# A change to a kernel

A Trainium2 kernel in raw Bass. Each change is traced through the code before it is run; then its result is given, and at the end why.

## The inputs

From the reference program:

~~~python
kernel_name = 'mk_adaln_ffn_d1_seqx_r2_412dc3'
~~~

The reference program's inputs, by name, type and shape:

~~~text
x: float32 [32, 128, 512]
itok_B_0_63: int32 [32]
L0_cond_W: float32 [64, 512, 512]
L0_cond_b: float32 [64, 512]
L0_ffn_w_gate: float32 [1536, 512]
L0_ffn_w_up: float32 [1536, 512]
L0_ffn_w_down: float32 [512, 1536]
~~~

## The kernel

This version passes the check below. Parts that the changes do not touch are left out, as marked.

~~~python
from contextlib import ExitStack
import concourse.bass as bass
from concourse import mybir
B, S, H = 32, 128, 512
CATS = 64
INNER = 1536
BLOCK = 32
P = 128
CHUNK = 512
CHUNKS = B * S // CHUNK
BPC = CHUNK // S
KH = H // P
NT = INNER // P
ROW = NT * CHUNK
PIECE_TILES = 3
PIECE = PIECE_TILES * CHUNK
Q = NT // PIECE_TILES
PIECES = Q * CHUNKS
WCOLS = INNER * H // P
WBLOCKS = WCOLS // BLOCK
TILE_BLOCKS = 512 // BLOCK
SLICES = 3
WSLICES = WCOLS // 512
# ... lines 24 to 26 left out
RING = 4
SPILLED = 19
KEPT = PIECES - SPILLED
AHEAD = 6
PASS2 = {5: (0, 0, 3, 4), 6: (4, 4, 4, 4), 7: (4, 4, 1, 0)}
MSLOTS = 4
# ... lines 33 to 38 stand in the diff
EVEN_AT, ODD_AT = 21, 22
WARM = 11
ACT_QMAX = 32767.0
W_QMAX = 7.0
# ... lines 43 to 46 left out
def adaln_ffn(nc, x, cats, cond_w, cond_b, w_gate, w_up, w_down, out):
# ... lines 48 to 50 left out
    gate_dram = nc.dram_tensor("gate_scratch", (PIECES, P, PIECE), f32, kind="Internal").ap()
    up_dram = nc.dram_tensor("up_scratch", (PIECES, P, PIECE), f32, kind="Internal").ap()
    prod_dram = nc.dram_tensor("product_scratch", (SPILLED, P, PIECE), f32, kind="Internal").ap()
    ctx = ExitStack()
    with ctx:
        arena = ctx.enter_context(nc.sbuf_tensor("arena", [P, 207 * 1024], mybir.dt.uint8))
        base = nc.sbuf_base - 207 * 1024
        def place(name, offset, shape, dt):
            return nc.alloc_sbuf_tensor_at(name, [P] + shape, dt, offset=base + offset)
        K = 1024
        wt_gate = place("wt_gate", 0, [2, KH, INNER], f16)
        prod_ring = place("prod_ring", 0, [RING, PIECE], f32)
        prod_kept = place("prod_kept", 24 * K, [KEPT - 2 * RING, PIECE], f32)
        cond_head = place("cond_head", 24 * K, [CHUNKS - 1, KH, CHUNK], f32)
        xq_head = place("xq_head", 24 * K, [CHUNKS - 1, KH, 2, CHUNK], f16)
        bias_rows = place("bias_rows", 80 * K, [H], f32)
# ... lines 67 to 72 left out
        code = place("code", 80 * K, [2, PIECE], i16)
        sigq = place("sigq", 86 * K, [PIECE], u16)
        cmag = place("cmag", 89 * K, [2, PIECE], i16)
        act_codes = place("act_codes", 0, [PIECES, PIECE], i16)
        wt_up = place("wt_up", 96 * K, [2, KH, INNER], f16)
        wt_down = place("wt_down", 120 * K, [2, NT, H], f16)
        w_ring = place("w_ring", 96 * K, [BPC, KH, H], f32)
        x_ring = place("x_ring", 128 * K, [BPC, H], f32)
        xt = place("xt", 136 * K, [2, KH, S], f32)
        R = 144 * K
        wf = place("wf", R, [WSLICES, 512], f32)
        wparts = place("wparts", R + 24 * K, [WSLICES, 2, 512], f16)
        stage = place("stage", R + 36 * K, [2, PIECE_TILES, CHUNK], f32)
        gate_ring = place("gate_ring", R, [RING, PIECE], f32)
        sig = place("sig", R + 24 * K, [2, PIECE], f32)
        back_ring = place("back_ring", R, [AHEAD, PIECE], f32)
        cond_last = place("cond_last", R + 48 * K, [1, KH, CHUNK], f32)
        xq_last = place("xq_last", R + 48 * K, [1, KH, 2, CHUNK], f16)
        up_ring = place("up_ring", R, [AHEAD, PIECE], f32)
        up_extra = place("up_extra", R + 48 * K, [1, PIECE], f32)
        umag = place("umag", 96 * K, [MSLOTS, PIECE], i16)
        junk = place("junk", 108 * K, [2, PIECE], bf16)
        o_even = place("o_even", 96 * K, [Q, 2, PIECE_TILES, CHUNK], f16)
        o_odd_head = place("o_odd_head", R + 44 * K, [Q // 2, 2, PIECE_TILES, CHUNK], f16)
        o_odd_tail = place("o_odd_tail", 0, [Q // 2, 2, PIECE_TILES, CHUNK], f16)
        gate_odd = place("gate_odd", R, [PIECE], f32)
        ocode = place("ocode", R + 6 * K, [2, PIECE], i16)
        sgn = place("sgn", R + 12 * K, [2, PIECE], i16)
# ... lines 101 to 106 stand in the diff
        ident32 = place("ident32", C + 4608, [P], f32)
        ident16 = place("ident16", C + 5120, [P], f16)
        bias = place("bias", C + 5376, [B, KH], f32)
        cat_f = place("cat_f", C + 5888, [B], f32)
        cat_row = place("cat_row", C + 6016, [B], i32)
# ... lines 112 to 118 left out
        cat_id = place("cat_id", C + 7008, [B], i32)
        assert C + 7136 <= 207 * K
        def cond_chunk_at(i):
            last = isinstance(i, int) and i == CHUNKS - 1
            return cond_last[:, 0:1, :, :] if last else cond_head[:, bass.ds(i, 1), :, :]
        def xq_at(i, part):
            last = isinstance(i, int) and i == CHUNKS - 1
            return xq_last[:, 0:1, :, part, :] if last else xq_head[:, bass.ds(i, 1), :, part, :]
# ... lines 127 to 153 left out
        def o_slot(h, q):
            if h == 0:
                return o_even[:, q, :, :, :]
            return o_odd_head[:, q, :, :, :] if q < Q // 2 else o_odd_tail[:, q - Q // 2, :, :, :]
# ... lines 158 to 163 left out
        def due(count, at, of):
            return -(-(at + 1) * count // of) + -at * count // of
# ... lines 166 to 169 left out
        psum = [ctx.enter_context(nc.psum_tensor(f"bank{n}", [P, CHUNK], f32)) for n in range(6)]
        wt_bank = ctx.enter_context(nc.psum_tensor("wt_bank", [P, 2, KH, P], f16))
        bias_bank = ctx.enter_context(nc.psum_tensor("bias_bank", [P, 512], f32))
        def up_bank(i, n):
            if isinstance(i, int) and i == 2 * CHUNKS - 1 and n >= BANKS:
# ... lines 175 to 179 left out
        def down_bank(h, r):
            if h == 0:
                return psum[r][:, :]
            if r < 2:
                return psum[BPC + r][:, :]
            if r == 2:
                return wt_bank[:, :, :, :].rearrange("p h k n -> p (h k n)").bitcast(f32)
            return bias_bank[:, :]
        TURN_BANKS = (wt_bank, bias_bank, psum[5], psum[4], psum[3], psum[2])
        def turn_bank(n):
            bank = TURN_BANKS[n if n < len(TURN_BANKS) else n % 2]
            if bank is wt_bank:
                return wt_bank[:, :, :, :]
# ... lines 193 to 199 stand in the diff
        x_in = [sem(f"x_in{n}") for n in range(BPC)]
        ident_made, kx_made, spare_made = sem("ident_made"), sem("kx_made"), sem("spare_made")
        onehot_made, bias_summed, bias_ready = sem("onehot_made"), sem("bias_summed"), sem("bias_ready")
        x_turned, x_copied = sem("x_turned"), sem("x_copied")
# ... lines 204 to 208 left out
        wt_ready = [sem(f"wt_ready{n}") for n in range(SLICES)]
# ... lines 210 to 227 left out
        up_again_in = [sem(f"up_again_in{n}") for n in range(2)]
        gate_again_in = [sem(f"gate_again_in{n}") for n in range(2)]
        sgn_made, signed_made = sem("sgn_made"), sem("signed_made")
        ucode_made, prod_used = sem("ucode_made"), sem("prod_used")
# ... lines 232 to 237 stand in the diff
        third_high, third_ready = sem("third_high"), sem("third_ready")
        head_signs, head_codes = sem("head_signs"), sem("head_codes")
        part_max, all_max = sem("part_max"), sem("all_max")
        scalar_step, scale_ready = sem("scalar_step"), sem("scale_ready")
        pm = [scalar_column() for _ in range(8)]
        am = [scalar_column() for _ in range(8)]
        (WG, COND, WU, WD, GATE, ACTV, UP, PROD) = range(8)
# ... lines 245 to 249 left out
        c_o, s_o, k_o, k_y = (scalar_column() for _ in range(4))
# ... lines 251 to 253 left out
        x_flat = x
        wg_view = w_gate.rearrange("(n p) h -> p n h", p=P)
        wu_view = w_up.rearrange("(n p) h -> p n h", p=P)
        wd_view = w_down.rearrange("(m p) i -> p m i", p=P)
        wf_down = wf[:, :, :].rearrange("p (m j) c -> p m (j c)", m=KH)
        def piece_rows(dram, n):
            return dram[bass.ds(n, 1), :, :].rearrange("a p n -> (a p) n")
        def held(eng, value):
            if not isinstance(value, int):
# ... lines 263 to 266 left out
        def _(sp):
            def load_x_batch(i, r, first):
                b = BPC * i + r
                if not first:
                    turned = held(sp, b - BPC + 1)
                    sp.wait_ge(idx_in, 16)
                    sp.wait_ge(x_turned, turned)
                sp.dma_start(x_ring[:, r, :],
                             x_flat[bass.ds(b, 1), :, :].rearrange("a s d -> (a s) d")).then_inc(x_in[r], 16)
            def load_w_batch(i, r, first):
                b = BPC * i + r
                cat = sp.value_load(cat_id[0:1, bass.ds(b, 1)], min_val=0, max_val=CATS - 1)
                sp.wait_ge(idx_in, 16)
# ... lines 280 to 287 left out
            sp.dma_start(cat_id[0:1, :], cats.rearrange("(a n) -> a n", a=1)).then_inc(idx_in, 16)
            for r in range(2):
                load_x_batch(0, r, True)
            sp.wait_ge(idx_in, 16)
            for r in range(BPC):
# ... lines 293 to 309 stand in the diff
                sp.wait_ge(idx_in, 16)
                sp.wait_ge(wdown_maxed, m + 1)
                sp.dma_start(wd_tile[:, :], wd_view[:, bass.ds(m, 1), :].rearrange("p a i -> p (a i)"))\
                    .then_inc(wdown_tile_in, 16)
            sp.wait_ge(w_low, 2 * WSLICES)
            for m in range(KH):
                sp.dma_start(wf_down[:, m, :], wd_view[:, m, :]).then_inc(wdown_in[m], 16)
            def load_gate(j):
                n = gate_piece(j)
                sp.wait_ge(stage_out[n % Q % 2], stored(n, 0))
# ... lines 320 to 323 left out
            sp.wait_ge(w_low, 3 * WSLICES)
# ... lines 325 to 338 left out
            def load_up(p):
# ... lines 340 to 344 left out
                else:
                    sp.wait_ge(tile_done, 2 * NT * CHUNKS)
                sp.wait_ge(stage_out[n % Q % 2], stored(n, 1))
# ... lines 348 to 353 left out
            def load_x(b, r):
                sp.dma_start(x_res[:, r % 2, :], x_flat[bass.ds(b, 1), :, :].rearrange("a s d -> (a s) d"))\
# ... lines 356 to 358 left out
            for q, at in ((0, EVEN_AT), (1, ODD_AT)):
                sp.wait_ge(umag_made, max_of(at) + 1)
                load_gate_again(q, q)
                load_up(LOADED - 2 + q)
            sp.wait_ge(tile_copied, 2 * NT * CHUNKS)
# ... lines 364 to 371 left out
            for n in range(Q + 1):
                sp.wait_ge(umag_made, PIECES - 1 if n == 0 else PIECES)
                sp.wait_ge(ucode_made, n + 1)
                sp.wait_ge(sgn_made, n + 1)
                load_again(n + 2, n)
            for n in range(Q + 1, 2 * Q + 1):
                sp.wait_ge(ucode_made, n + 1)
# ... lines 379 to 385 stand in the diff
                        sp.wait_ge(ucode_made, used)
                        sp.wait_ge(sgn_made, used)
                        load_again(Q * i + 2 * Q + r + 3, r + 1)
                    made = held(sp, BPC * i + r + 1)
                    sp.wait_ge(idx_in, 16)
# ... lines 391 to 405 stand in the diff
                pool.wait_ge(part_max, which + 1)
                nc.gpsimd.partition_all_reduce(am[which], pm[which], P, RMAX).then_inc(all_max, 1)
            for which in range(PROD + 1):
                over_partitions(which)
        @block.scalar
        def _(act):
            act.dma_start(cat_row[0:CATS, :], cats.rearrange("(a n) -> a n", a=1).to_broadcast([CATS, B]))\
                .then_inc(bias_in, 16)
            act.dma_start(bias_rows[0:CATS, :], cond_b).then_inc(bias_in, 16)
# ... lines 415 to 421 left out
            def high_part(w, n, slot, used):
                act.wait_ge(w_stepped, WSLICES * w + n + 1)
                if used:
                    act.wait_ge(wt_ready[slot], used)
                nc.scalar.activation(wparts[:, bass.ds(slot, 1), 0, :].rearrange("p a c -> p (a c)"),
                                     wf[:, bass.ds(n, 1), :].rearrange("p a c -> p (a c)"),
                                     ACT.Copy, scale=w_mul[w]).then_inc(w_high, 1)
            def copy_wt(n):
                act.wait_ge(w_turned, n + 1)
                nc.scalar.activation(wt_gate[:, :, :, n * P:(n + 1) * P], turn_bank(n), ACT.Copy).then_inc(w_copied, 1)
            def turn_wt(w, it, j):
                n = WSLICES * w + SLICES * it + j
# ... lines 434 to 440 left out
            def cond_chunk(i, first, weights=None):
                for r in range(BPC):
                    copy_xt(i, r, first)
                    if weights == 1 and r == 1:
                        act.wait_ge(wscale_ready, 1)
                    if weights is not None and r >= weights:
                        high_part(0, BPC * (i - 4) + r - 1, BPC * (i - 4) + r - 1, 0)
# ... lines 448 to 465 left out
            def copy_tile(i, n, first, dram, side):
                q, t = n // PIECE_TILES, NT * i + n
                done = 16 * (Q // 2) * i + 16 * (q // 2)
                if n % PIECE_TILES == 0 and (not first or q >= 2):
                    act.wait_ge(stage_out[q % 2], done)
                    act.wait_ge(piece_maxed, Q * i + q - 1)
# ... lines 472 to 540 left out
            def up_magnitude(k):
# ... lines 542 to 549 left out
                if LOADED <= k < LOADED + 2:
                    if k == LOADED:
                        act.wait_ge(tile_copied, 2 * NT * CHUNKS)
# ... lines 553 to 559 left out
            def first_up_codes(cols, signs, codes):
                nc.scalar.activation(sgn[:, 0, cols], gate_again(0)[:, cols], ACT.Sign).then_inc(signs, 1)
                nc.scalar.activation(ocode[:, 0, cols], up_again(0)[:, cols], ACT.Copy, scale=k_u).then_inc(codes, 1)
            def up_codes(i, first):
                for q in range(1 if first else 0, Q):
                    act.wait_ge(gate_again_in[q % 2], 32 * i + (16 if q < 2 else 32))
                    if not first or q >= 2:
                        act.wait_ge(signed_made, Q * i + q - 1)
                    nc.scalar.activation(sgn[:, q % 2, :], gate_again(q), ACT.Sign).then_inc(sgn_made, 1)
                    if not first or q >= 2:
                        act.wait_ge(up_again_in[q % 2], 32 * i + (0 if q < 2 else 16))
                    if not first or q >= 2:
                        act.wait_ge(o_ready, Q * i + q - 1)
# ... lines 573 to 583 left out
            first_up_codes(TAIL, sgn_made, ucode_made)
            act.wait_ge(umag_made, PIECES)
            up_codes(0, True)
            with act.Fori(1, CHUNKS) as i:
                up_codes(i, False)
        @block.tensor
        def _(pe):
            def spare_matmuls(count):
# ... lines 592 to 598 stand in the diff
                pe.wait_ge(x_in[r], 16 * i + 16)
                if not first or r >= 2:
                    pe.wait_ge(x_copied, b - 1)
                by_part = x_ring[:, r, :].rearrange("s (p k) -> s k p", k=KH)
                for k in range(KH):
                    mm = nc.tensor.transpose(psum[4 + r % 2][:, k * S:(k + 1) * S], by_part[:, k, :], ident32[:, :])
                mm.then_inc(x_turned, 1)
            def cond_matmul(i, r, first, last=False, between=None):
# ... lines 607 to 611 left out
                if last:
                    pe.wait_ge(cond_copied, B - BPC + 1)
                for m in range(KH):
                    bank = psum[0] if last and m < KH // 2 else psum[r]
                    for k in range(KH):
                        mm = nc.tensor.matmul(bank[:, m * S:(m + 1) * S], w_ring[:, r, k, m * P:(m + 1) * P],
                                              xt[:, r % 2, k, :], start=(k == 0), stop=(k == KH - 1))
                    if last and m == KH // 2 - 1:
                        mm.then_inc(last_half_done, 1)
                    if between and m == KH // 2 - 1:
                        between()
                mm.then_inc(cond_done, 1)
            def cond_halves(r, between):
                pe.wait_ge(x_copied, r + 1)
                for ks in (range(KH // 2), range(KH // 2, KH)):
                    if ks.start and between:
                        between()
                    pe.wait_ge(w_in[r] if ks.start else w_head_in[r], 16)
# ... lines 630 to 637 stand in the diff
                mm.then_inc(cond_done, 1)
            def turn_w(n):
                pe.wait_ge(w_low, n + 1)
                if n >= len(TURN_BANKS):
                    pe.wait_ge(w_copied, n - 5 if n < len(TURN_BANKS) + 2 else n - 1)
                elif TURN_BANKS[n] is psum[3]:
                    pe.wait_ge(cond_copied, B)
                elif TURN_BANKS[n] is psum[2]:
                    pe.wait_ge(cond_copied, B - 1)
                elif TURN_BANKS[n] is psum[4] or TURN_BANKS[n] is psum[5]:
                    pe.wait_ge(x_copied, B)
                for h in range(2):
                    for k in range(KH):
                        mm = nc.tensor.transpose(turn_bank(n)[:, h, k, :], wparts[:, n, h, k * P:(k + 1) * P], ident16[:, :])
                mm.then_inc(w_turned, 1)
            def sum_bias_and_turn():
                pe.wait_ge(onehot_made, 1)
                for m in range(KH):
                    mm = nc.tensor.matmul(bias_bank[:, m * B:(m + 1) * B], bias_rows[0:CATS, m * P:(m + 1) * P],
                                          onehot[0:CATS, :], start=True, stop=True)
# ... lines 658 to 664 stand in the diff
                cond_matmul(0, 3, True, False, lambda: turn_x(1, 0, False))
            def cond_chunk(i, first, last):
                for r in range(BPC):
                    if r < BPC - 1:
                        turn_x(i, r + 1, first)
                    elif not last:
# ... lines 671 to 677 stand in the diff
                cond_chunk(i, False, False)
            cond_chunk(CHUNKS - 1, False, True)
            def tile_matmul(i, c, n, wt, first):
                t = NT * i + n
                bank = up_bank(i, n)
                if isinstance(i, int) and i == 2 * CHUNKS - 1 and n >= BANKS:
# ... lines 684 to 687 left out
                for k in range(KH):
                    if first and n == 0:
                        pe.wait_ge(xq_ready, k + 1)
                    w_hi, w_lo = (wt[:, h, k, n * P:(n + 1) * P] for h in range(2))
                    x_hi, x_lo = (xq_at(c, h)[:, :, k, :].rearrange("p a s -> p (a s)") for h in range(2))
                    nc.tensor.matmul(bank, w_hi, x_hi, start=(k == 0), stop=False)
                    nc.tensor.matmul(bank, w_hi, x_lo, start=False, stop=False)
                    mm = nc.tensor.matmul(bank, w_lo, x_hi, start=False, stop=(k == KH - 1))
                mm.then_inc(tile_done, 1)
            def gate_chunk(i):
                first = isinstance(i, int) and i == 0
                if not first:
                    pe.wait_ge(xq_ready, KH + i)
                for n in range(NT):
# ... lines 702 to 704 left out
                    if first and n < WSLICES - TURNED:
# ... lines 706 to 720 left out
            def down_tile(h, q, r, t):
                k, bank = PIECE_TILES * q + t, down_bank(h, r)
                o_hi, o_lo = (o_slot(h, q)[:, part, t, r * P:(r + 1) * P] for part in range(2))
                nc.tensor.matmul(bank, o_hi, wt_down[:, 0, k, :], start=(k == 0), stop=False)
                nc.tensor.matmul(bank, o_hi, wt_down[:, 1, k, :], start=False, stop=False)
                return nc.tensor.matmul(bank, o_lo, wt_down[:, 0, k, :], start=False, stop=(k == NT - 1))
            def piece_by_thirds(q):
                for t in range(PIECE_TILES):
                    last = t == PIECE_TILES - 1
                    k, count = PIECE_TILES * q + t, q + 1 if last else (PIECE_TILES - 1) * q + t + 1
                    pe.wait_ge(ohigh_made if last else third_high, count)
                    for r in range(BPC):
                        o_hi = o_slot(0, q)[:, 0, t, r * P:(r + 1) * P]
                        for part in range(2):
                            nc.tensor.matmul(down_bank(0, r), o_hi, wt_down[:, part, k, :],
                                             start=(k == 0 and part == 0), stop=False)
                    pe.wait_ge(o_ready if last else third_ready, count)
                    for r in range(BPC):
                        o_lo = o_slot(0, q)[:, 1, t, r * P:(r + 1) * P]
                        mm = nc.tensor.matmul(down_bank(0, r), o_lo, wt_down[:, 0, k, :], start=False, stop=False)
                mm.then_inc(piece_used, 1)
            def down_quarter(i, h, q, first):
                pe.wait_ge(o_ready, Q * i + q + 1)
                for r in range(BPC):
                    if q == 0 and not first:
                        pe.wait_ge(y_made, BPC * (i - 2) + r + 1)
                    for t in range(PIECE_TILES):
                        mm = down_tile(h, q, r, t)
                    if q == Q - 1:
# ... lines 750 to 755 stand in the diff
            pe.wait_ge(max_used, PIECES - 1)
            for n in range(WARM):
                nc.tensor.matmul(down_bank(1, 1), wt_down[:, 0, n, 0:P], wt_down[:, 0, n, :], start=True, stop=True)
            for h in range(2):
                for q in range(Q):
                    if h == 0 and q < 2:
# ... lines 762 to 771 stand in the diff
            def link(ins):
                steps[0] += 1
                ins.then_inc(scalar_step, 1)
                dve.wait_ge(scalar_step, steps[0])
# ... lines 776 to 779 left out
            for n in (1, 2, 4, 8, 16):
                link(V.tensor_scalar(ramp[:, n:2 * n], ramp[:, 0:n], float(n), None, ALU.add))
            link(V.transpose(ramp_turned[:, :], ramp[:, :]))
            for g in range(P // 32):
                mine = slice(32 * g, 32 * g + 32)
                done = V.tensor_scalar(ident32[mine, mine], ramp[mine, :], ramp_turned[mine, 0:1], None, ALU.is_equal)
                if g < P // 32 - 1:
# ... lines 787 to 789 left out
            for g in range(CATS // 32):
                mine = slice(32 * g, 32 * g + 32)
                link(V.tensor_scalar(part_f[mine, :], ramp_turned[mine, 0:1], 32.0 * g, None, ALU.add))
            V.tensor_copy(ident16[:, :], ident32[:, :]).then_inc(ident_made, 1)
            dve.wait_ge(bias_in, 32)
# ... lines 795 to 797 left out
            def weight_steps(w, which):
                link(V.tensor_scalar(wstep[:, w, :], wstep[:, w, :], 1.0 / W_QMAX, TINY, ALU.mult, ALU.max))
                link(V.reciprocal(wrecip[:, w, :], wstep[:, w, :]))
                V.tensor_reduce(pm[which], wstep[:, w, :], AX.X, ALU.max).then_inc(part_max, 1)
            def weight_scale(w, which):
                dve.wait_ge(all_max, which + 1)
                mul_i, div_i, e_i = (a.bitcast(i32) for a in (w_mul[w], w_div[w], tmp[1]))
                link(V.tensor_scalar(tmp[0], am[which], W_QMAX, None, ALU.mult))
                link(V.tensor_scalar(e_i, tmp[0].bitcast(i32), 23, None, ALU.logical_shift_right))
                link(V.tensor_scalar(tmp[2].bitcast(i32), e_i, -1.0, 268.0, ALU.mult, ALU.add))
                link(V.tensor_scalar(mul_i, tmp[2].bitcast(i32), 23, None, ALU.logical_shift_left))
                link(V.tensor_scalar(tmp[2].bitcast(i32), e_i, 14.0, None, ALU.subtract))
                steps[0] += 1
                V.tensor_scalar(div_i, tmp[2].bitcast(i32), 23, None, ALU.logical_shift_left).then_inc(scalar_step, 1)
                dve.wait_ge(scalar_step, steps[0])
                V.tensor_copy(tmp[0], am[which]).then_inc(wscale_ready, 1)
            def blocks(a, w, n):
                return a[:, w, bass.ds(n * TILE_BLOCKS, TILE_BLOCKS)].unsqueeze(2).to_broadcast([P, TILE_BLOCKS, BLOCK])
            def quantise_slice(w, n):
                count = WSLICES * w + n + 1
                flat = wf[:, bass.ds(n, 1), :].rearrange("p a c -> p (a c)")
                by_block = wf[:, bass.ds(n, 1), :].rearrange("p a (g e) -> p (a g) e", e=BLOCK)
                V.tensor_tensor(by_block, by_block, blocks(wrecip, w, n), ALU.mult).then_inc(w_scaled, 1)
                dve.wait_ge(w_scaled, count)
                V.tensor_scalar(flat, flat, ROUND, ROUND, ALU.add, ALU.subtract).then_inc(w_rounded, 1)
                dve.wait_ge(w_rounded, count)
                V.tensor_tensor(by_block, by_block, blocks(wstep, w, n), ALU.mult).then_inc(w_stepped, 1)
            def low_part(w, n, slot):
                dve.wait_ge(w_high, WSLICES * w + n + 1)
                dve.wait_ge(w_stepped, WSLICES * w + n + 1)
                high, low = (wparts[:, bass.ds(slot, 1), h, :].rearrange("p a c -> p (a c)") for h in range(2))
                V.scalar_tensor_tensor(out=low, in0=wf[:, bass.ds(n, 1), :].rearrange("p a c -> p (a c)"),
                                       scalar=w_mul[w], in1=high, op0=ALU.mult, op1=ALU.subtract).then_inc(w_low, 1)
            def add_bias(i, r):
                b = BPC * i + r
                dve.wait_ge(cond_done, b + 1)
                if isinstance(i, int) and b < HALVED:
# ... lines 835 to 841 stand in the diff
                V.tensor_tensor(cond_chunk_at(i)[:, :, :, r * S:(r + 1) * S].rearrange("p a k s -> p (a k) s"),
                                psum[r][:, :].rearrange("p (k s) -> p k s", k=KH),
                                bias[:, bass.ds(b, 1), :].rearrange("p a k -> p (a k)").unsqueeze(2).to_broadcast([P, KH, S]),
                                ALU.add).then_inc(cond_copied, 1)
            def cond_chunk(i, weights=None, between=None):
                for r in range(BPC):
                    if weights is not None:
                        n = BPC * (i - 4) + r
                        quantise_slice(0, n)
                        if r >= weights:
                            low_part(0, n - 2, n - 2)
                    add_bias(i, r)
                    if between:
                        between(r)
                dve.wait_ge(cond_copied, BPC * i + BPC)
                V.tensor_reduce(cond_max[:, bass.ds(i, 1)],
                                cond_chunk_at(i).rearrange("p a k s -> p (a k s)"),
                                AX.X, ALU.max, apply_absolute_value=True)
            dve.wait_ge(bias_summed, 1)
            V.tensor_copy(bias[:, :, :], bias_bank[:, 0:KH * B].rearrange("p (k b) -> p b k", k=KH)).then_inc(bias_ready, 1)
# ... lines 862 to 884 stand in the diff
                link(V.tensor_reduce(cond_max[:, at:at + 1], cond_last[:, 0, ks, cols], AX.XY, ALU.max,
                                     apply_absolute_value=True))
            old = (BPC - 1) * S
            for r in range(BPC - 1):
                if r < 2:
                    low_part(0, WSLICES - 2 + r, WSLICES - 2 + r)
                add_bias(CHUNKS - 1, r)
            dve.wait_ge(cond_copied, B - 1)
            last_max(CHUNKS - 1, slice(0, old))
            for half in range(2):
                ks = slice(half * KH // 2, (half + 1) * KH // 2)
                if half == 0:
                    dve.wait_ge(last_half_done, 1)
                else:
                    dve.wait_ge(cond_done, B)
                V.tensor_tensor(cond_last[:, 0, ks, old:CHUNK],
                                psum[half * (BPC - 1)][:, ks.start * S:ks.stop * S].rearrange("p (k s) -> p k s", s=S),
                                bias[:, B - 1, ks].unsqueeze(2).to_broadcast([P, KH // 2, S]),
                                ALU.add).then_inc(cond_copied if half else last_half_copied, 1)
                if half == 0:
                    dve.wait_ge(last_half_copied, 1)
                else:
                    dve.wait_ge(cond_copied, B)
                last_max(CHUNKS + half, slice(old, CHUNK), ks)
            V.tensor_reduce(pm[COND], cond_max[:, :], AX.X, ALU.max).then_inc(part_max, 1)
            dve.wait_ge(all_max, COND + 1)
            link(V.tensor_scalar(s_x, am[COND], 1.0 / ACT_QMAX, TINY, ALU.mult, ALU.max))
            V.reciprocal(k_x, s_x).then_inc(kx_made, 1)
            dve.wait_ge(kx_made, 1)
            def split_codes(i, k=None):
# ... lines 915 to 918 left out
                V.tensor_scalar(high, code, ROUND32, ROUND32, ALU.add, ALU.subtract).then_inc(xhigh_made, 1)
# ... lines 920 to 922 left out
            def x_codes(i):
                whole = cond_chunk_at(i).rearrange("p a k s -> p (a k s)")
                V.tensor_scalar(xcode[:, :], whole, k_x, None, ALU.mult).then_inc(xcode_made, 1)
                dve.wait_ge(xcode_made, i + 1)
                split_codes(i)
            def piece_max(i, q, side):
                dve.wait_ge(tile_copied, NT * (CHUNKS * side + i) + PIECE_TILES * (q + 1))
                V.tensor_reduce(tile_max[:, side, bass.ds(Q * i + q, 1)], stage[:, q % 2, :, :].rearrange("p t c -> p (t c)"),
                                AX.X, ALU.max, apply_absolute_value=True).then_inc(piece_maxed, 1)
            def last_piece_max(side):
                for n, (a, b) in enumerate(((0, PIECE_TILES - 1), (PIECE_TILES - 1, PIECE_TILES))):
                    if n and side:
                        dve.wait_ge(tile_done, 2 * NT * CHUNKS)
                        part = up_bank(2 * CHUNKS - 1, NT - 1)
                    else:
                        dve.wait_ge(tile_copied, NT * CHUNKS * (side + 1) - PIECE_TILES + b)
                        part = stage[:, 1, a:b, :].rearrange("p t c -> p (t c)")
# ... lines 940 to 947 left out
            def gate_chunk(i, w):
                it = i if w == 1 else i - 4
                last = isinstance(i, int) and i == CHUNKS - 1
# ... lines 951 to 979 left out
            V.tensor_scalar(xcode[:, 0:CHUNK], cond_head[:, 0, 0, :], k_x, None, ALU.mult).then_inc(xcode_made, 1)
# ... lines 981 to 987 left out
            dve.wait_ge(wup_in, 16)
# ... lines 989 to 1025 left out
            def code_magnitude(j):
# ... lines 1027 to 1029 left out
                V.tensor_scalar(cmag[:, j % 2, :], code[:, j % 2, :], -1.0, None, ALU.mult).then_inc(neg_made, 1)
                dve.wait_ge(neg_made, mags_to(j))
                V.tensor_tensor(cmag[:, j % 2, :], code[:, j % 2, :], cmag[:, j % 2, :], ALU.max).then_inc(mag_vector, 1)
            def max_step(j):
# ... lines 1034 to 1044 left out
                if SPILLED + RING <= j < PIECES - RING:
                    at = j - SPILLED - RING
                    dve.wait_ge(tile_done, NT * (CHUNKS + -(-(6 * at + 6) // 8)))
                V.tensor_tensor_reduce(product_at(j), cmag[:, j % 2, :], sigq[:, :], 1.0, 0.0, ALU.mult, ALU.max,
                                       p_max[:, j:j + 1]).then_inc(product_made, 1)
            def act_step(m):
                n = gate_piece((SPILLED + m) % PIECES)
                used = -(-(3 * (n + 1) - 24) // 8)
                if used > 0 and 3 * n < 80:
                    dve.wait_ge(tile_done, NT * (CHUNKS + min(used, CHUNKS - 1)))
# ... lines 1055 to 1062 left out
                V.tensor_scalar(act_piece(n), src, k_p, None, ALU.mult).then_inc(act_made, 1)
# ... lines 1064 to 1095 left out
            def product_max(k):
# ... lines 1097 to 1099 left out
                V.tensor_tensor_reduce(junk[:, k % 2, :], act_piece(max_piece(k)), umag[:, k % MSLOTS, :], 1.0, 0.0,
                                       ALU.mult, ALU.max, o_max[:, k:k + 1]).then_inc(max_used, 1)
# ... lines 1102 to 1106 left out
            def signed_up(i, q):
                dve.wait_ge(ucode_made, Q * i + q + 1)
                dve.wait_ge(sgn_made, Q * i + q + 1)
                V.tensor_tensor(ocode[:, q % 2, :], ocode[:, q % 2, :], sgn[:, q % 2, :], ALU.mult).then_inc(signed_made, 1)
            def signed_third(q, t):
                cols, last = slice(t * CHUNK, (t + 1) * CHUNK), t == PIECE_TILES - 1
                dve.wait_ge(head_codes if q == 0 and t == 0 else ucode_made, q + 1)
                dve.wait_ge(head_signs if q == 0 and t == 0 else sgn_made, q + 1)
                V.tensor_tensor(ocode[:, q, cols], ocode[:, q, cols], sgn[:, q, cols], ALU.mult)\
                    .then_inc(signed_made if last else third_signed, 1)
            step_from_max(PROD, o_max[:, :], c_o, s_o, k_o, lambda: signed_third(0, 0))
            dve.wait_ge(scale_ready, R_PROD)
            def codes_by_thirds(q):
                for t in range(PIECE_TILES):
                    cols, last = slice(t * CHUNK, (t + 1) * CHUNK), t == PIECE_TILES - 1
# ... lines 1122 to 1125 left out
                    dve.wait_ge(signed_made if last else third_signed, count)
                    V.scalar_tensor_tensor(out=ocode[:, q, cols], in0=act_codes[:, q, cols], scalar=k_o,
                                           in1=ocode[:, q, cols], op0=ALU.mult, op1=ALU.mult)\
                        .then_inc(prod_used if last else third_coded, 1)
                    dve.wait_ge(prod_used if last else third_coded, count)
                    V.tensor_scalar(high, ocode[:, q, cols], ROUND32, ROUND32, ALU.add, ALU.subtract)\
                        .then_inc(ohigh_made if last else third_high, 1)
                    dve.wait_ge(ohigh_made if last else third_high, count)
                    V.tensor_tensor(low, ocode[:, q, cols], high, ALU.subtract)\
                        .then_inc(o_ready if last else third_ready, 1)
            def product_codes(i, q, h, first, last=False):
# ... lines 1137 to 1139 left out
                V.scalar_tensor_tensor(out=ocode[:, q % 2, :], in0=act_piece(n), scalar=k_o, in1=ocode[:, q % 2, :],
                                       op0=ALU.mult, op1=ALU.mult).then_inc(prod_used, 1)
                dve.wait_ge(prod_used, n + 1)
                if not first and q < Q - 1:
                    dve.wait_ge(piece_used, (Q - 1) * (i - 2) + q + 1)
                elif not first:
                    dve.wait_ge(out_done, BPC * (i - 1))
# ... lines 1147 to 1149 left out
                V.tensor_tensor(low, ocode[:, q % 2, :], high, ALU.subtract).then_inc(o_ready, 1)
                if not (last and q == Q - 1):
                    signed_up(i + (q + 1) // Q, (q + 1) % Q)
            def finish_tile(i, r, h, first):
                dve.wait_ge(out_done, BPC * i + r + 1)
                dve.wait_ge(xres_in[r % 2], 32 * i + (16 if r < 2 else 32))
                if not first or r >= 2:
                    dve.wait_ge(y_out_done[r % 2], 32 * i + (0 if r < 2 else 16))
                V.scalar_tensor_tensor(out=y_out[:, r % 2, :], in0=down_bank(h, r), scalar=k_y, in1=x_res[:, r % 2, :],
                                       op0=ALU.mult, op1=ALU.add).then_inc(y_made, 1)
            for h in range(2):
                for q in range(Q):
                    if h == 0 and q < 2:
                        codes_by_thirds(q)
                        if q:
                            signed_up(0, q + 1)
                            link(V.tensor_scalar(s_o, capped, c_o, None, ALU.mult))
                            V.tensor_scalar(k_y, s_o, w_div[2], None, ALU.mult).then_inc(ky_made, 1)
# ... lines 1168 to 1172 left out
            def down_pair(pair, first, last):
                for h in range(2):
                    i = 2 * pair + h
                    for q in range(Q):
                        product_codes(i, q, h, False, last and h == 1)
                        finish_tile(i - 2, q, h, first and h == 0)
            down_pair(1, True, False)
# ... lines 1180 to 1188 stand in the diff
    import numpy as _np
    import concourse.bacc as _bacc
    from concourse import mybir as _mybir
    from concourse.bass_utils import run_bass_kernel_spmd as _run
# ... lines 1193 to 1198 left out
    for i, (shape, dtype) in enumerate(_OUTS):
# ... lines 1200 to 1205 left out
~~~

## The check

Each version is built for the chip and then run in the instruction-level simulator with its race detector on. The run must end, and the outputs must be finite and agree with the reference within bounds. A version can fail by a data race, a semaphore race, a deadlock, NaN or inf, wrong values, a read of memory that it has not written, or a refusal by the build. The simulator fills memory that was never written with NaN and refuses most reads of bytes that still belong to an earlier tile.

## Change 1, to the kernel above

~~~diff
--- before.py
+++ after.py
@@ -33,6 +33,7 @@
 ACT_MAG = 3
 TURNED = 7
 HALVED = 2
+GATE_AT = 6
 LOCAL = 4
 LOADED = PIECES - LOCAL
 UP_SLOTS = (5, 0, 1, 2, 3, 4, 6, 5, 0, 1, 2, 3, 4, 6, 5, 0, 1, 2, 3, 4, 6, 5, 0, 1, 2, 6, 3, 4)
@@ -101,6 +102,8 @@
         gate_even = place("gate_even", R + 30 * K, [PIECE], f32)
         x_res = place("x_res", R + 36 * K, [2, H], f32)
         y_out = place("y_out", R + 40 * K, [2, H], f32)
+        x_tail = place("x_tail", R + 30 * K, [2, H], f32)
+        y_tail = place("y_tail", R, [2, H], f32)
         C = R + 56 * K
         wstep = place("wstep", C, [3, WBLOCKS], f32)
         wrecip = place("wrecip", C + 2304, [3, WBLOCKS], f32)
@@ -193,7 +196,8 @@
             return bank[:, :].bitcast(f16).rearrange("p (h k n) -> p h k n", h=2, k=KH)
         def sem(name):
             return ctx.enter_context(nc.semaphore(name))
-        idx_in, bias_in, wgate_in, wup_in = sem("idx_in"), sem("bias_in"), sem("wgate_in"), sem("wup_in")
+        idx_in, bias_in, wup_in = sem("idx_in"), sem("bias_in"), sem("wup_in")
+        wgate_in = [sem(f"wgate_in{m}") for m in range(KH)]
         w_in = [sem(f"w_in{n}") for n in range(BPC)]
         w_head_in = [sem(f"w_head_in{n}") for n in range(HALVED)]
         halves_copied = sem("halves_copied")
@@ -232,6 +236,9 @@
         ocode_made, ohigh_made, o_ready = sem("ocode_made"), sem("ohigh_made"), sem("o_ready")
         xres_in = [sem(f"xres_in{n}") for n in range(2)]
         y_out_done = [sem(f"y_out_done{n}") for n in range(2)]
+        xtail_in, ytail_made = sem("xtail_in"), sem("ytail_made")
+        ytail_out = [sem(f"ytail_out{n}") for n in range(3)]
+        left_done, right_done = sem("left_done"), sem("right_done")
         ky_made = sem("ky_made")
         out_done, y_made, piece_used = sem("out_done"), sem("y_made"), sem("piece_used")
         third_signed, third_coded = sem("third_signed"), sem("third_coded")
@@ -293,17 +300,17 @@
                 load_w_batch(0, r, True)
                 if 1 <= r < BPC - 1:
                     load_x_batch(0, r + 1, True)
-            def load_chunk(i, gate_parts):
+            def load_chunk(i):
                 for r in range(BPC):
                     load_x_batch(i, r, False)
                     load_w_batch(i, r, False)
-                    if r in gate_parts:
-                        at = SLICES * gate_parts[r]
-                        sp.dma_start(wf[:, at:at + SLICES, :], wg_view[:, at:at + SLICES, :]).then_inc(wgate_in, 16)
-            load_chunk(1, {3: 0})
-            load_chunk(2, {0: 1, 1: 2, 3: 3})
-            with sp.Fori(3, CHUNKS) as i:
-                load_chunk(i, {})
+                    if isinstance(i, int) and 0 <= BPC * i + r - GATE_AT < WSLICES:
+                        n = BPC * i + r - GATE_AT
+                        sp.dma_start(wf[:, n, :], wg_view[:, n, :]).then_inc(wgate_in[n // SLICES], 16)
+            for i in range(1, 5):
+                load_chunk(i)
+            with sp.Fori(5, CHUNKS) as i:
+                load_chunk(i)
             sp.wait_ge(w_low, WSLICES)
             sp.dma_start(wf[:, :, :], wu_view).then_inc(wup_in, 16)
             with sp.Fori(0, KH) as m:
@@ -379,7 +386,7 @@
                 sp.wait_ge(sgn_made, n + 1)
                 load_again(n + 2, n)
             def finish_chunk(i, pairs_left, last):
-                for r in range(BPC):
+                for r in range(BPC // 2 if last else BPC):
                     if r < pairs_left:
                         used = held(sp, Q * i + 2 * Q + r + 2)
                         sp.wait_ge(idx_in, 16)
@@ -391,15 +398,22 @@
                     sp.wait_ge(y_made, made)
                     sp.dma_start(out[bass.ds(BPC * i + r, 1), :, :].rearrange("a s h -> (a s) h"),
                                  y_out[:, r % 2, :]).then_inc(y_out_done[r % 2], 16)
-                    if not last or r < 2:
+                    if not last:
                         load_x(BPC * i + r + 2, r)
             with sp.Fori(0, CHUNKS - 3) as i:
                 finish_chunk(i, BPC, False)
             finish_chunk(CHUNKS - 3, 1, False)
             finish_chunk(CHUNKS - 2, 0, False)
+            sp.wait_ge(sgn_made, PIECES - 1)
+            sp.dma_start(x_tail[:, :, :], x_flat[B - 2:B, :, :].rearrange("a s d -> s a d")).then_inc(xtail_in, 16)
             finish_chunk(CHUNKS - 1, 0, True)
+            for n, (b, cols) in enumerate(((B - 2, slice(0, H)), (B - 1, slice(0, H // 2)), (B - 1, slice(H // 2, H)))):
+                sp.wait_ge(ytail_made, n + 1)
+                sp.dma_start(out[b, :, cols], y_tail[:, b - B + 2, cols]).then_inc(ytail_out[n], 16)
             for r in range(2):
-                sp.wait_ge(y_out_done[r], 16 * B // 2)
+                sp.wait_ge(y_out_done[r], 16 * (B - 2) // 2)
+            for n in range(3):
+                sp.wait_ge(ytail_out[n], 16)
         @block.gpsimd
         def _(pool):
             def over_partitions(which):
@@ -592,7 +606,7 @@
                 for _ in range(count):
                     nc.tensor.matmul(psum[1][:, :], spare[:, 0:P], spare[:, :], start=True, stop=True)
             pe.wait_ge(spare_made, 1)
-            spare_matmuls(8)
+            spare_matmuls(9)
             pe.wait_ge(ident_made, 1)
             def turn_x(i, r, first):
                 b = BPC * i + r
@@ -630,8 +644,8 @@
                     for m in range(KH):
                         if r and m == 1:
                             pe.wait_ge(bias_ready, 1)
-                        if r and m == 2:
-                            pe.wait_ge(halves_copied, 1)
+                        if r and m >= 2:
+                            pe.wait_ge(halves_copied, m - 1)
                         for k in ks:
                             mm = nc.tensor.matmul(half_bank(r, m)[:, m * S:(m + 1) * S], w_ring[:, r, k, m * P:(m + 1) * P],
                                                   xt[:, r % 2, k, :], start=(k == 0), stop=(k == KH - 1))
@@ -658,7 +672,9 @@
                 mm.then_inc(bias_summed, 1)
                 turn_x(0, 1, True)
             def first_cond_chunk():
-                cond_halves(0, sum_bias_and_turn)
+                sum_bias_and_turn()
+                spare_matmuls(3)
+                cond_halves(0, None)
                 cond_halves(1, lambda: turn_x(0, 2, True))
                 pe.wait_ge(cond_copied, 1)
                 cond_matmul(0, 2, True, False, lambda: turn_x(0, 3, True))
@@ -671,7 +687,6 @@
                         turn_x(i + 1, 0, False)
                     cond_matmul(i, r, first, last and r == BPC - 1)
             turn_x(0, 0, True)
-            spare_matmuls(5)
             first_cond_chunk()
             pe.wait_ge(cond_copied, HALVED)
             with pe.Fori(1, CHUNKS - 1) as i:
@@ -750,6 +765,29 @@
                         mm.then_inc(out_done, 1)
                 if q < Q - 1:
                     mm.then_inc(piece_used, 1)
+            def last_quarter(q):
+                pe.wait_ge(o_ready, PIECES - Q + q + 1)
+                for r in range(BPC - 1):
+                    if q == 0:
+                        pe.wait_ge(y_made, BPC * (CHUNKS - 3) + r + 1)
+                    for t in range(PIECE_TILES):
+                        mm = down_tile(1, q, r, t)
+                    if q == Q - 1:
+                        mm.then_inc(out_done, 1)
+                if q == 0:
+                    pe.wait_ge(y_made, BPC * (CHUNKS - 2) + 1)
+                for half, bank in enumerate((down_bank(1, BPC - 1), down_bank(0, 0))):
+                    cols = slice(half * H // 2, (half + 1) * H // 2)
+                    for t in range(PIECE_TILES):
+                        k = PIECE_TILES * q + t
+                        o_hi, o_lo = (o_slot(1, q)[:, part, t, (BPC - 1) * P:BPC * P] for part in range(2))
+                        nc.tensor.matmul(bank[:, cols], o_hi, wt_down[:, 0, k, cols], start=(k == 0), stop=False)
+                        nc.tensor.matmul(bank[:, cols], o_hi, wt_down[:, 1, k, cols], start=False, stop=False)
+                        mm = nc.tensor.matmul(bank[:, cols], o_lo, wt_down[:, 0, k, cols], start=False, stop=(k == NT - 1))
+                    if q == Q - 1:
+                        mm.then_inc(right_done if half else left_done, 1)
+                if q < Q - 1:
+                    mm.then_inc(piece_used, 1)
             for j in range(SLICES):
                 pe.wait_ge(wt_ready[j], 64 * KH)
             pe.wait_ge(tile_copied, 2 * NT * CHUNKS)
@@ -762,10 +800,14 @@
                         piece_by_thirds(q)
                     else:
                         down_quarter(h, h, q, True)
-            with pe.Fori(1, CHUNKS // 2) as pair:
+            with pe.Fori(1, CHUNKS // 2 - 1) as pair:
                 for h in range(2):
                     for q in range(Q):
                         down_quarter(2 * pair + h, h, q, False)
+            for q in range(Q):
+                down_quarter(CHUNKS - 2, 0, q, False)
+            for q in range(Q):
+                last_quarter(q)
         @block.vector
         def _(dve):
             steps = [0]
@@ -835,7 +877,7 @@
                     for m in (0, 3, 1, 2):
                         done = V.tensor_scalar(cond_head[:, 0, m, r * S:(r + 1) * S], half_bank(r, m)[:, m * S:(m + 1) * S],
                                                bias[:, b, m:m + 1], None, ALU.add)
-                        if m == 3:
+                        if m in (0, 3):
                             done.then_inc(halves_copied, 1)
                     done.then_inc(cond_copied, 1)
                     return
@@ -862,23 +904,22 @@
             dve.wait_ge(bias_ready, 1)
             cond_chunk(0)
             def gate_blocks(m):
-                dve.wait_ge(wgate_in, 16 * m + 16)
+                dve.wait_ge(wgate_in[m], 16 * SLICES)
                 part = WBLOCKS // KH
                 V.tensor_reduce(wstep[:, 0, m * part:(m + 1) * part],
                                 wf[:, SLICES * m:SLICES * (m + 1), :].rearrange("p n (g e) -> p (n g) e", e=BLOCK),
                                 AX.X, ALU.max, apply_absolute_value=True).then_inc(wblocks_maxed, 1)
             def in_chunk_3(r):
-                if r < 3:
-                    gate_blocks(r + 1)
-                if r == 2:
+                if r == 1:
+                    gate_blocks(2)
+                if r == 3:
+                    gate_blocks(3)
                     dve.wait_ge(wblocks_maxed, KH)
                     weight_steps(0, WG)
-                if r == 3:
-                    weight_scale(0, WG)
-            cond_chunk(1)
-            cond_chunk(2, None, lambda r: gate_blocks(0) if r == 3 else None)
+            cond_chunk(1, None, lambda r: gate_blocks(0) if r == 3 else None)
+            cond_chunk(2, None, lambda r: gate_blocks(1) if r == 2 else None)
             cond_chunk(3, None, in_chunk_3)
-            cond_chunk(4, 2)
+            cond_chunk(4, 2, lambda r: weight_scale(0, WG) if r == 0 else None)
             with dve.Fori(5, CHUNKS - 1) as i:
                 cond_chunk(i, 0)
             def last_max(at, cols, ks=slice(0, KH)):
@@ -1180,9 +1221,19 @@
             with dve.Fori(2, CHUNKS // 2 - 1) as pair:
                 down_pair(pair, False, False)
             down_pair(CHUNKS // 2 - 1, False, True)
-            for h in range(2):
-                for r in range(BPC):
-                    finish_tile(CHUNKS - 2 + h, r, h, False)
+            for r in range(BPC):
+                finish_tile(CHUNKS - 2, r, 0, False)
+            for r in range(2):
+                finish_tile(CHUNKS - 1, r, 1, False)
+            dve.wait_ge(out_done, B - 1)
+            dve.wait_ge(xtail_in, 16)
+            V.scalar_tensor_tensor(out=y_tail[:, 0, :], in0=down_bank(1, 2), scalar=k_y, in1=x_tail[:, 0, :],
+                                   op0=ALU.mult, op1=ALU.add).then_inc(ytail_made, 1)
+            for half, bank in enumerate((down_bank(1, BPC - 1), down_bank(0, 0))):
+                cols = slice(half * H // 2, (half + 1) * H // 2)
+                dve.wait_ge(right_done if half else left_done, 1)
+                V.scalar_tensor_tensor(out=y_tail[:, 1, cols], in0=bank[:, cols], scalar=k_y, in1=x_tail[:, 1, cols],
+                                       op0=ALU.mult, op1=ALU.add).then_inc(ytail_made, 1)
 _INS = ['x', 'itok_B_0_63', 'L0_cond_W', 'L0_cond_b', 'L0_ffn_w_gate', 'L0_ffn_w_up', 'L0_ffn_w_down']
 _OUTS = [((B, S, H), 'float32')]
 def kernel(**inputs):
~~~

### Trace

1. Hunks in order.
- `GATE_AT = 6`.
- `x_tail` at R+30K and `y_tail` at R, 4 KiB each.
- `wgate_in` becomes a list of KH=4. New semaphores are `xtail_in`, `ytail_made`, `ytail_out[3]`, `left_done`, `right_done`.
- SP: gate weights load one slice per batch, and chunks 1 to 4 are unrolled.
- SP: `finish_chunk` for the last chunk makes two stores and no x load. A tail load, three tail stores and new final waits follow.
- PE: spare matmul counts move (8 to 9, 5 removed, 3 added), `halves_copied` is waited at m=2 and m=3, and the bias sum goes before `cond_halves(0)`.
- PE: `last_quarter` splits tile 31 over `bias_bank` and `psum[0]`, and the pair loop is shortened.
- DVE: `halves_copied` is incremented after m=0 and m=3, the gate maxima and `weight_scale` move, and the tail tiles are written to `y_tail`.

2. Constants: CHUNKS=8, BPC=4, KH=4, NT=12, Q=4, PIECES=32, WCOLS=6144, WSLICES=12, SLICES=3, B=32.

3. Gate loads. `n = BPC * i + r - GATE_AT` gives n=0 at b=6 (i=1, r=2), n=5 at b=11, n=11 at b=17 (i=4, r=1). All are inside `range(1, 5)`, and the guard is false in `Fori(5, CHUNKS)`. Each `wgate_in[m]` gets three increments of 16, and `wait_ge(wgate_in[m], 16 * SLICES)` asks 48, the full total. Could a partial sum pass? No: 48 needs all three DMAs complete, which is what the Trainium skill's page on DMA requires.

4. Can DVE block SP here? `gate_blocks(0)` stands after tile 7 is copied and needs b=8's slice, behind `x_turned` >= 5 and the reuse of tile 4's weight slot. `gate_blocks(1)`, after tile 10, needs b=11, which reuses tile 7's slots. `gate_blocks(2)`, after tile 13, needs b=14 and the slots of tile 10. `gate_blocks(3)`, after tile 15, needs b=17 and the slots of tile 13. Each of those tiles is already copied, so there is no cycle.

5. `weight_steps(0, WG)` runs at chunk 3, r=3 after `wblocks_maxed` reaches KH. `quantise_slice(0, 0)` in chunk 4 needs `wstep` and `wrecip`, both linked. `weight_scale` now follows `add_bias(4, 0)`. ACT waits `wscale_ready` only after `copy_xt(4, 1)`. Does tile 16's matmul need ACT beyond that point? It needs `turn_x(4, 1)` (x_copied >= 16) and x_copied 17, both before the wait. DVE's first `low_part` is at r=2, after `w_mul` is linked. Closed.

6. First chunk. `sum_bias_and_turn()` needs `onehot_made`, which DVE makes from `bias_in` alone, and `x_in[1]`, whose load SP issues up front. `spare_matmuls(3)` writes `psum[1]` before `cond_halves(0, None)` starts; matmuls complete in program order and nobody reads `psum[1]` yet. `between` is None and guarded by `if ks.start and between`.

7. `halves_copied`. DVE's order is (0, 3, 1, 2), with increments after m=0 (value 1) and m=3 (value 2). PE for r=1 waits 1 at m=2 and 2 at m=3. Which banks are reused? The body of `half_bank` is left out. Both reused banks used to be covered by the copy of m=3, the second in order, so the first two copies free two banks. The new waits are sound if m=2 takes the bank of r=0's m=0 and m=3 that of m=3. The printed lines neither contradict that pairing nor prove it. Tile 1's own increments come only after tile 0's two, so they cannot meet these waits early.

8. `x_tail` occupies R+30K to R+34K, inside `gate_even` (R+30K to R+36K) and below `x_res` at R+36K. SP waits `sgn_made` >= 31. The Sign of piece 30 (chunk 7, q=2), the last even one, is increment 31. The last reload, Q*5+8+0+3=31, is issued in `finish_chunk(5, 1, False)`, so SP does not block its own feeder.

9. `y_tail` occupies R to R+4K, inside `gate_odd`; `ocode` begins at R+6K. The last reader of `gate_odd` is the Sign of piece 31. DVE waited `sgn_made` >= 32 in `signed_up(7, 3)` before it writes. Closed.

10. SP counts. In `finish_chunk(6)` the loads are tiles 26 to 29. `xres_in[0]` has 15 loads, 240, and `finish_tile(7, 0)` waits 32*7+16=240. It also waits `y_out_done[0]` >= 224, the stores of tiles 0 to 26. The last chunk stores 28 and 29 after `y_made` 29 and 30. The final wait is 16*30//2=240, which is 15 stores per slot. Tail stores cover tile 30 and the two halves of 31, each after `ytail_made` 1, 2, 3, incremented in order by DVE. The final `ytail_out` waits cover all three. Shapes are [128, 512] and [128, 256] on both sides, and the x_tail view is [128, 2, 512].

11. PE tail. `Fori(1, 3)` covers chunks 2 to 5, then chunk 6 on `h=0` and `last_quarter`. The latter waits `o_ready` 29+q, up to 32. For r=0..2 at q=0 it waits `y_made` 21, 22, 23, tiles 20 to 22 of the same banks. For r=3 it waits `y_made` 25: tile 23 has left `bias_bank` and tile 24 has left `psum[0]`.

12. Is waiting on 25 a cycle? DVE reaches `finish_tile(6, 0)` after `product_codes(7, 3)`, whose waits are `piece_used` up to 18 and `out_done` 24, all from chunks up to 5. It then waits `out_done` 25, from chunk 6, ahead of `last_quarter` on PE. No cycle. `out_done` afterwards rises to 29, 30, 31, matching the waits 29, 30 and B-1.

13. Accumulation and collisions. Each half is a group alone in its bank: `bias_bank` columns 0:256 and `psum[0]` columns 256:512. Only k=0's first matmul has start, so no group clears another's bits under the Trainium skill's PSUM page. While DVE reads the left half in `bias_bank`, PE writes `psum[0]`; tiles 25 to 27 are in `psum[1]` to `psum[3]`. `right_done` orders the last read. The scalar_tensor_tensor takes one PSUM tensor, one SBUF tensor and a pointer scalar, all from partition 0, which is legal.

14. No fault appears on the printed lines. The riskiest access is r=1's m=2 matmul after only one copied half, whose bank map is not printed. Next is the right half in `psum[0]`, closed by `pe.wait_ge(y_made, BPC * (CHUNKS - 2) + 1)`. The forecast is a pass, with a bank race at step 7 as the remaining doubt.

Verdict before the run: it passes the check (chance of passing: 86 in 100).

### Result

The version passed the check. It also gave the right result on a Trainium2 chip.

## Why change 1 passed

A near version failed with a semaphore race:

~~~text
SemaphoreRace: DVE (I-5108) waits for semaphore $102 wgate_in >= 48, which can be met by SP (I-283) (incremented it to 48) and also by SP (I-323) (incremented it to 80): on hardware the wait may pass after either.
~~~

From that version to this one:

~~~diff
--- before.py
+++ after.py
@@ -197,5 +197,6 @@
         def sem(name):
             return ctx.enter_context(nc.semaphore(name))
-        idx_in, bias_in, wgate_in, wup_in = sem("idx_in"), sem("bias_in"), sem("wgate_in"), sem("wup_in")
+        idx_in, bias_in, wup_in = sem("idx_in"), sem("bias_in"), sem("wup_in")
+        wgate_in = [sem(f"wgate_in{m}") for m in range(KH)]
         w_in = [sem(f"w_in{n}") for n in range(BPC)]
         w_head_in = [sem(f"w_head_in{n}") for n in range(HALVED)]
@@ -306,5 +307,5 @@
                     if isinstance(i, int) and 0 <= BPC * i + r - GATE_AT < WSLICES:
                         n = BPC * i + r - GATE_AT
-                        sp.dma_start(wf[:, n, :], wg_view[:, n, :]).then_inc(wgate_in, 16)
+                        sp.dma_start(wf[:, n, :], wg_view[:, n, :]).then_inc(wgate_in[n // SLICES], 16)
             for i in range(1, 5):
                 load_chunk(i)
@@ -904,5 +905,5 @@
             cond_chunk(0)
             def gate_blocks(m):
-                dve.wait_ge(wgate_in, 16 * SLICES * (m + 1))
+                dve.wait_ge(wgate_in[m], 16 * SLICES)
                 part = WBLOCKS // KH
                 V.tensor_reduce(wstep[:, 0, m * part:(m + 1) * part],
~~~

The riskiest change is the split of the gate load into 12 single-slice DMAs, because DVE reads `wf` a quarter (three of twelve slices) at a time while SP is already loading later slices. What keeps it right is `then_inc(wgate_in[n // SLICES], 16)` with `dve.wait_ge(wgate_in[m], 16 * SLICES)`. Each semaphore gets exactly three increments of 16, and the wait asks for all 48, so only that quarter's own DMAs can meet it.

The near version put all 12 on one `wgate_in` and waited for `16 * SLICES * (m + 1)`. The value 48 in the message matches m = 0. I-283 brings the count to 48 and I-323 to 80, which is five slices. Slices 3 and 4 go out at batches 9 and 10, so likely both can be in flight while DVE waits for slices 0 to 2.

The Trainium skill's DMA page gives the rule. A DMA's 16 increments come from engines that finish independently, so when DMAs share a semaphore, a later one's early increments can fill the count before an earlier one has landed. `gate_blocks(0)` could then take its maxima from stale bytes.

At the tail, `pe.wait_ge(y_made, BPC * (CHUNKS - 2) + 1)` asks for 25. Tiles 23 and 24 have then been read, so `bias_bank` and `psum[0]` are free for the halves of tile 31.

The trace in hindsight. The forecast was right. Step 3 decided it: three increments of 16 per `wgate_in[m]`, and a wait for the full 48, is exactly what the near version lacked. Step 4 shows that SP is not blocked, and steps 11 to 13 close the split of tile 31 over two banks. Step 7 rested on the body of `half_bank`, which is left out. The result settles that doubt for the checker: waiting `m - 1` copied halves before m = 2 and m = 3 raised no race. The chip gave the right result too, though that run alone does not prove the bank map. Step 6's account of `onehot_made` also leans on left-out lines.

To carry over. When one load is split into several DMAs that a reader consumes in groups, it is safe if each group has its own semaphore, or if the later groups' increments are ordered after the wait or after the increments it counts, and if the wait asks for the full total. A running total on one shared semaphore can be met by later DMAs in flight that are ordered after neither.
